# A change to a kernel

A Trainium2 kernel in raw Bass. Each change is traced through the code before it is run; then its result is given, and at the end why.

## The inputs

From the reference program:

~~~python
kernel_name = 'mk_gnn_preln_d2_gnn_r8_b52c8a'
~~~

The reference program's inputs, by name, type and shape:

~~~text
x: float32 [6250, 128]
src: int32 [106250]
dst: int32 [106250]
edge_attr_128: float32 [106250, 128]
edge_weight: float32 [106250]
L0_gnn_W_msg: float32 [384, 128]
L0_gnn_W_self: float32 [128, 128]
L1_gnn_W1_l: float32 [128, 128]
L1_gnn_b1_l: float32 [128]
L1_gnn_W1_r: float32 [128, 128]
L1_gnn_W2_l: float32 [128, 128]
L1_gnn_b2_l: float32 [128]
L1_gnn_W2_r: float32 [128, 128]
~~~

## The kernel

This version passes the check below. Parts that the changes do not touch are left out, as marked.

~~~python
import concourse.bass as bass
from concourse import mybir
from contextlib import ExitStack
F32 = mybir.dt.float32
F16 = mybir.dt.float16
FP8 = mybir.dt.float8e4
I32 = mybir.dt.int32
ALU = mybir.AluOpType
ACT = mybir.ActivationFunctionType
AX = mybir.AxisListType
X0, XP = 4, 8
HI_BY, LO_BY = "AAAAADD", "PPPPPDD"
# ... lines 13 to 18 left out
D = 5
SL = 128
HW = 64
OW = 76
STRAY = 30
STEP = 384
HSCALE = 4096.0
WSCALE = 256.0
# ... lines 27 to 33 stand in the diff
        self.g = -(-e // 512)
        self.ep = self.g * 512
        self.nt = self.g * 4
        self.nw = n // D
        self.wg = -(-self.nw // 128)
        self.hb = -(-(self.ep // 64) // 128)
        self.nh = -(-self.nw // HW)
        self.key = D * self.nb
        self.kx = self.key + D
        self.qg = groups
        assert n % (2 * D) == 0 and self.ep - e >= 128 and 2 * self.kx <= 512
        self.base, self.wid = [], []
        for g in range(self.g):
            u = min(1.0, (512 * g + 256) / e)
            half = min(OW // 2, round(8 + STRAY * n ** .5 / 79 * max(.2, 2 * (u * (1 - u)) ** .5)))
            self.wid.append(2 * half if g < self.g - 1 else OW)
            for j in range(4):
# ... lines 51 to 58 stand in the diff
        self.bank2 = {g: (max(self.base[4 * g], self.from2) - self.from2) // STEP for g in range(self.g2, self.g)}
        assert self.base[4 * self.g2] >= self.from2
    def windows(self, hh):
# ... lines 62 to 68 stand in the diff
        self.sem, self.n, self.ops, self.seen = sem, 0, [], {}
        self.at, self.cost = 0.0, cost
    def wait(self, *tokens):
        for t in tokens:
            if t is None:
                continue
            sem, v = t
            if self.seen.get(id(sem), 0) < v:
                self.seen[id(sem)] = v
                self.ops.append(lambda e, sem=sem, v=v: e.wait_ge(sem, v))
                self.at = max(self.at, self.due.get((id(sem), v), 0.0) + 0.1)
    def run(self, f, cost=None):
        self.at += cost or self.cost
        self.ops.append(f)
    def mark(self, f, cost=None):
        self.n += 1
        self.at += cost or self.cost
        self.due[id(self.sem), self.n] = self.at
        self.ops.append(lambda e: f(e).then_inc(self.sem, 1))
        return (self.sem, self.n)
    def dma(self, f, ds, cost=2.5):
        ds.n += 16
        self.at += self.cost
        self.due[id(ds.sem), ds.n] = self.at + cost
        self.ops.append(lambda e: f(e).then_inc(ds.sem, 16))
        return (ds.sem, ds.n)
class DmaSem:
    def __init__(self, sem):
        self.sem, self.n = sem, 0
class Steps:
    def __init__(self, rounds):
        self.rounds = rounds
        self.ops = {x: [] for x in ("SP", "PO", "AC", "PE", "DV")}
    def do(self, engine, f, after=None, then=None):
        ops = self.ops[engine]
        if after is not None:
            link, n = after
            ops.append(lambda e, i: e.wait_ge(link, n))
# ... lines 107 to 112 left out
def general_path(nc, T, S, out, sem, M, P):
    NB, NP, NT = S.nb, S.np, S.nt
    rows = NP + 128
    acc = [nc.dram_tensor(f"acc{i}_d", [rows, w], F32).ap() for i, w in enumerate((258, 128, 128))]
    x1_d, h0_d, h1_d, h2_d = (nc.dram_tensor(n, [NP, 128], F32).ap() for n in ("x1_d", "h0g_d", "h1_d", "h2g_d"))
# ... lines 118 to 128 left out
    L = Steps(1)
# ... lines 130 to 138 left out
    L.do("SP", lambda e, i: e.sem_inc(go, 1), (stored, 48))
# ... lines 140 to 143 left out
        L.do("PO", lambda e, i: e.sem_clear(po_dma))
        L.do("PO", lambda e, i: e.sem_inc(then, 1))
    def edges(table, a, first):
        w = 258 if first else 128
        L = Steps(NT)
        tile = lambda v, i: v[ds(i * 128, 128), :]
        L.do("SP", lambda e, i: e.dma_start(coli[:, 0:1], tile(src_r, i)), (go, 1), (to_po, 16))
        L.do("SP", lambda e, i: e.dma_start(coli[:, 1:2], tile(dst_r, i)), None, (to_po, 16))
        L.do("SP", lambda e, i: e.dma_start(col[:, 0:1], tile(ew_r, i)), None, (to_po, 16))
        L.do("SP", lambda e, i: e.dma_start(drow, dst_c[:, ds(i * 128, 128)].to_broadcast([128, 128])), None, (to_po, 16))
        if first:
            L.do("SP", lambda e, i: e.dma_start(msg[:, 128:256], tile(T["ea"], i)), None, (to_po, 16))
# ... lines 156 to 158 left out
        L.do("DV", lambda e, i: e.tensor_copy(col[:, 1:2], coli[:, 1:2]), (gathered, 1), (dv, 1))
        L.do("DV", lambda e, i: e.tensor_scalar(eq, drow, col[:, 1:2], 0.0, ALU.is_equal, ALU.add,
                                                accum_out=rsum[:, 257:258]), (dv, 1), (dv, 1))
        L.do("DV", lambda e, i: e.scalar_tensor_tensor(junk, drow, col[:, 1:2], low, ALU.is_equal, ALU.mult,
                                                       accum_out=col[:, 2:3]), (dv, 1), (dv, 1))
        L.do("DV", lambda e, i: e.tensor_tensor(col[:, 3:4], dummy, col[:, 1:2], ALU.subtract), (dv, 1), (dv, 1))
        L.do("DV", lambda e, i: e.scalar_tensor_tensor(col[:, 4:5], col[:, 2:3], 0.5, col[:, 3:4], ALU.is_gt, ALU.mult),
             (dv, 1), (dv, 1))
        L.do("DV", lambda e, i: e.tensor_tensor(coli[:, 2:3], col[:, 4:5], col[:, 1:2], ALU.add), (dv, 1),
             (dv, 1) if first else (eq_pe, 1))
        if first:
            L.do("DV", lambda e, i: e.tensor_scalar(eqw, eq, col[:, 0:1], None, ALU.mult), (dv, 1), (eq_pe, 1))
            L.do("PE", lambda e, i: e.matmul(P["PA"][:, 0:257], eqw, msg[:, 0:257], start=True, stop=True), (eq_pe, 1), (sums, 1))
            L.do("DV", lambda e, i: e.tensor_copy(rsum[:, 0:257], P["PA"][:, 0:257]), (sums, 1), (dv_po, 1))
        else:
            L.do("PE", lambda e, i: e.matmul(P["PA"][:, 0:128], eq, msg[:, 0:128], start=True, stop=True), (eq_pe, 1), (sums, 1))
            L.do("DV", lambda e, i: e.tensor_copy(rsum[:, 0:128], P["PA"][:, 0:128]), (sums, 1), (dv_po, 1))
# ... lines 176 to 180 left out
    W, bb, idn = M["W"], M["bb"], M["idn"]
# ... lines 182 to 187 left out
        L.do("DV", lambda e, i: e.tensor_copy(tT[:, 0:128 * m], P["PA"][:, 0:128 * m]), (pe, 1), (dv_pe, 1))
# ... lines 189 to 195 left out
        L.do("DV", lambda e, i: e.tensor_scalar(s1[:, 8:9], s1[:, 7:8], 1e-5, None, ALU.add), (dv, 1), (dv_ac, 1))
        L.do("AC", lambda e, i: e.activation(s1[:, 9:10], s1[:, 8:9], ACT.Sqrt), (dv_ac, 1), (ac_dv, 1))
        L.do("DV", lambda e, i: e.reciprocal(s1[:, 10:11], s1[:, 9:10]), (ac_dv, 1), (dv, 1))
        L.do("DV", lambda e, i: e.tensor_scalar(s1[:, 11:12], s1[:, 10:11], by, None, ALU.mult), (dv, 1), (dv, 1))
        L.do("DV", lambda e, i: e.scalar_tensor_tensor(s1[:, 12:13], s1[:, 6:7], -1.0, s1[:, 11:12], ALU.mult, ALU.mult),
             (dv, 1), (dv_ac, 1))
        L.do("AC", lambda e, i: e.activation(o, v, ACT.Relu, bias=s1[:, 12:13], scale=s1[:, 11:12]), (dv_ac, 1), then)
    L = Steps(NB)
    L.do("SP", lambda e, i: e.dma_start(nX, blk(T["x"], i)), (go, 1), (to_dv, 16))
    L.do("DV", lambda e, i: e.sem_inc(dv, 1), (to_dv, 16))
    normed(L, nX, o2, 1.0, (ac_sp, 1))
    L.do("SP", lambda e, i: e.dma_start(blk(h0_d, i), o2), (ac_sp, 1), (stored, 16))
    L.do("SP", lambda e, i: e.sem_inc(go, 1), (stored, 16))
    loops.append(L)
    edges(h0_d, acc[0], True)
    L = Steps(NB)
# ... lines 212 to 214 left out
    L.do("DV", lambda e, i: e.tensor_scalar(o1, nH, nA[:, 256:257], None, ALU.mult), (to_dv, 48), (dv_pe, 1))
    turned(L, (nA[:, 0:128], nA[:, 128:256], o1, nH), (W["WJ"], W["WE"], W["WI"], W["WS"]), (sums, 1))
    L.do("DV", lambda e, i: e.tensor_tensor(o1, P["PB"][:, 0:128], nX, ALU.add), (sums, 1), (dv, 1))
# ... lines 218 to 220 left out
    L.do("SP", lambda e, i: e.sem_inc(go, 1), (stored, 32))
    loops.append(L)
    def conv(a, h_d, wl, wr, by, bias):
        L = Steps(NB)
        L.do("SP", lambda e, i: e.dma_start(nA[:, 0:128], blk(a, i)), (go, 1), (to_dv, 16))
        L.do("SP", lambda e, i: e.dma_start(nA[:, 256:258], acc[0][ds(i * 128, 128), 256:258]), None, (to_dv, 16))
        L.do("SP", lambda e, i: e.dma_start(nX, blk(x1_d, i)), None, (to_dv, 16))
        L.do("SP", lambda e, i: e.dma_start(nH, blk(h_d, i)), None, (to_dv, 16))
        L.do("DV", lambda e, i: e.tensor_scalar(s1[:, 0:1], nA[:, 257:258], 1.0, None, ALU.max), (to_dv, 64), (dv, 1))
        L.do("DV", lambda e, i: e.reciprocal(s1[:, 1:2], s1[:, 0:1]), (dv, 1), (dv, 1))
        L.do("DV", lambda e, i: e.tensor_scalar(o2, nA[:, 0:128], s1[:, 1:2], by, ALU.mult, ALU.mult), (dv, 1), (dv_pe, 1))
        turned(L, (o2, nH), (wl, wr), (sums, 1))
        L.do("DV", lambda e, i: e.tensor_tensor(o1, P["PB"][:, 0:128], bias, ALU.add), (sums, 1), (dv, 1))
# ... lines 234 to 240 stand in the diff
    edges(h2_d, acc[2], False)
    L = conv(acc[2], h2_d, W["W2L"], W["W2R"], 1.0, bb[:, 1, :])
    L.do("DV", lambda e, i: e.tensor_reduce(s1[:, 2:3], o1, AX.X, ALU.max, negate=True), (dv, 1), (dv_ac, 1))
    L.do("AC", lambda e, i: e.activation(o2, o1, ACT.Exp, bias=s1[:, 2:3], accum_out=s1[:, 3:4]), (dv_ac, 1), (ac, 1))
    L.do("AC", lambda e, i: e.activation(s1[:, 4:5], s1[:, 3:4], ACT.Ln), (ac, 1), (ac_dv, 1))
    L.do("DV", lambda e, i: e.tensor_tensor(s1[:, 5:6], s1[:, 4:5], s1[:, 2:3], ALU.subtract), (ac_dv, 1), (dv, 1))
    L.do("DV", lambda e, i: e.scalar_tensor_tensor(o2, o1, s1[:, 5:6], nX, ALU.subtract, ALU.add), (dv, 1), (dv_sp, 1))
    L.do("SP", lambda e, i: e.dma_start(blk(out, i), o2), (dv_sp, 1), (stored, 16))
    L.do("SP", lambda e, i: e.sem_inc(go, 1), (stored, 16))
    L = Steps(1)
# ... lines 251 to 253 left out
def gnn_kernel(nc, T, S, out):
    NB, NP, G, NT, WG, HB = S.nb, S.np, S.g, S.nt, S.wg, S.hb
    KEY, KX, NH, NW = S.key, S.kx, S.nh, S.nw
    ctx = ExitStack()
    with ctx:
        def sb(name, shape, dt=F32):
            return ctx.enter_context(nc.sbuf_tensor(name, shape, dt))
        def sem(name):
            return ctx.enter_context(nc.semaphore(name))
        def dsem(name):
            return DmaSem(sem(name))
        h0_d = nc.dram_tensor("h0_d", [NP, 256], F16).ap()
        h2_d = nc.dram_tensor("h2_d", [NP, 256], F16).ap()
        sdw_d = nc.dram_tensor("sdw_d", [HB * 128 * 64, 3], I32).ap()
        cs_d = nc.dram_tensor("cs_d", [2, WG * 128 * D], F32).ap()
        c_d = nc.dram_tensor("c_d", [NH, 128, NB * HW * D], FP8).ap()
        xs = sb("xs", [128, NB, 128])
        agg = sb("agg", [128, NP])
        h0b = agg[:, :].bitcast(F16).rearrange("p (b f) -> p b f", f=256)
        h0 = agg[:, :].bitcast(F16).rearrange("p (b a f) -> p a b f", a=2, f=128)
        R = sb("R", [128, NB, 128])
        h1r = sb("h1r", [128, NB * 128])
        h1 = h1r[:, :].bitcast(F16).rearrange("p (a b f) -> p a b f", a=2, f=128)
        EAN, ESN, GAN, OHN, QN = 3, 3, 16, 3, 3
# ... lines 278 to 280 left out
        at = 0
# ... lines 282 to 289 left out
        CW = (NB + 1) * HW * D
        cbr = sb("cbr", [128, CW // 2])
        cb = cbr[:, :].bitcast(FP8)
# ... lines 293 to 326 left out
        zero16 = sb("zero16", [128, 128], F16)
        any16 = c16[:, 0:512]
# ... lines 329 to 338 stand in the diff
        rest = h1r[:, 384 * WG:NB * 128] if NB >= 3 * WG else sb("rest", [128, 97 * HB + 1])[:, :]
        before = rest[:, 0:64 * HB].bitcast(I32).rearrange("p (i s) -> p i s", s=64)
        dif = rest[:, 64 * HB:64 * HB + (65 * HB + 1) // 2].bitcast(F16)[:, 0:65 * HB].rearrange("p (i s) -> p i s", s=65)
        W = sb("W", [128, 8, 128])
        WI, WS, WJ, WE, W1L, W1R, W2L, W2R = (W[:, i, :] for i in range(8))
        bcol = sb("bcol", [128, 1])
        brow = sb("brow", [1, 2, 128])
        bb = sb("bb", [128, 2, 128])
# ... lines 347 to 349 left out
        HT = sb("HT", [128, 2, 512])
# ... lines 351 to 361 left out
        inv = sb("inv", [128, 2, NB])
# ... lines 363 to 372 left out
        P = {n: ctx.enter_context(nc.psum_tensor(n, [128, 512], F32)) for n in names}
        free = dict.fromkeys(names)
        Queue.due = {}
        PE, DV, AC, PO, SP = (Queue(sem("s_" + n), c) for n, c in (
            ("pe", .23), ("dv", .2), ("ac", .42), ("po", 1.04), ("sp", .06)))
        def mm(o, l, r, start, stop):
            return lambda e: e.matmul(o, l, r, start=start, stop=stop, skip_group_check=True)
        LATER = (None, 0)
        held, tasks = set(), []
        SPAN = .15
        def start(g, favour):
            tasks.append([favour, g, next(g)])
# ... lines 385 to 538 left out
            t_last = free["PC0"] = DV.mark(lambda e: e.tensor_copy(lastb, P["PC0"][:, 0:G]), .3)
# ... lines 540 to 626 left out
        d_ga = [dsem(f"d_ga{i}") for i in range(GAN)]
        t_eh, t_ga, t_oh, t_l0 = {}, {}, {}, {}
        PRODUCTS = ((0, 0), (0, 1), (1, 0), (1, 1))
        def split_hi(g):
            AC.wait(t_ea[g], t_mix, t_l0[4 * (g - ESN) + 3] if g >= ESN else None)
# ... lines 632 to 638 left out
        def gather(t):
            if t >= GAN:
                PO.wait(t_l0[t - GAN])
# ... lines 642 to 647 left out
        def onehot(g):
            w = S.wid[g]
            DV.wait(t_w16, t_IK, t_l0[4 * (g - OHN) + 3] if g >= OHN else None)
# ... lines 651 to 656 left out
        def tile(t):
            g, j = t // 4, t % 4
            k = S.bank[g]
            if t == 0 or (j == 0 and S.bank[g - 1] != k):
                PE.wait(free["PA"])
# ... lines 662 to 668 stand in the diff
            PE.wait(t_oh[g])
            for bank, v, ready in (("PA", (ga[:, t % GAN, 0:128], ga[:, t % GAN, 128:256]), t_ga[t]),
# ... lines 671 to 679 left out
        def quad(i):
# ... lines 681 to 683 left out
            PE.wait(t_id16, t_h0[piece_of[b1 - 1]], free["PM1"])
# ... lines 685 to 696 left out
            PE.wait(t_qht[i], t_wsc, free["PM0"], free["PV0"])
# ... lines 698 to 708 left out
            t_q0 = free["PM0"] = DV.mark(lambda e: e.tensor_tensor(x4, P["PM0"][:, 0:128 * m], x4, ALU.add), .6)
# ... lines 710 to 717 left out
        t_prep = {}
# ... lines 719 to 783 left out
        d_cs = dsem("d_cs")
# ... lines 785 to 798 left out
        def turn_counts():
            PE.wait(t_cs, free["PM0"])
# ... lines 801 to 803 left out
        def keep_counts():
            DV.wait(t_prep["cT"])
# ... lines 806 to 814 stand in the diff
            t_base[b] = DV.mark(lambda e: e.scalar_tensor_tensor(
                xs[:, b, :], R[:, b, :], sw[:, b:b + 1], xs[:, b, :], ALU.mult, ALU.add), .26)
# ... lines 817 to 846 left out
        def powers_turned(t):
            PE.wait(t, t_cst, free["PM1"])
# ... lines 849 to 855 stand in the diff
            t_prep["w1"] = (t1, t2)
# ... lines 857 to 864 left out
        n_prod, half_built = [(0, 0, 0)], []
        t_c, t_cst_half, t_ring, t_used = {}, {}, {}, {}
        d_cb = [dsem(f"d_cb{i}") for i in range(2)]
        t_row, t_made = {}, {}
        quads = [(hh, w, min(w + 4, S.windows(hh))) for hh in range(NH) for w in range(0, S.windows(hh), 4)]
# ... lines 870 to 872 left out
        def count_quad(i):
# ... lines 874 to 877 left out
            DV.wait(t_rk[w0 // 128], t_ring.get(i - QN), t_cst)
# ... lines 879 to 883 left out
        def count_quads():
# ... lines 885 to 889 left out
        def keep_counts_of(hh, w, bank, t):
# ... lines 891 to 893 left out
            else:
                AC.wait(t_cst_half[hh - 2], t_row[hh - 2], t_used.get(hh - 2))
# ... lines 896 to 904 left out
        def count_products():
# ... lines 906 to 929 left out
        def row_check(hh):
            yield DV, lambda: [t_c[hh]], []
# ... lines 932 to 941 stand in the diff
            a = AC.mark(lambda e: e.activation(AT[:, k % 2, :], P["PA"][:, :], ACT.Copy))
# ... lines 943 to 945 left out
        def turn(h, bl, tH, bank, ring):
# ... lines 947 to 957 left out
            AC.wait(t, t_ht[ring], t_prep["j"])
            t_turned[ring] = free[bank] = AC.mark(lambda e: e.activation(HT[:, ring, 0:128 * m], P[bank][:, 0:128 * m], ACT.Copy))
            held.discard(bank)
# ... lines 961 to 966 stand in the diff
                    PE.run(f)
# ... lines 968 to 973 stand in the diff
            free[bank] = DV.mark(lambda e: e.tensor_tensor(
                R[:, bl[0]:bl[-1] + 1, :], P[bank][:, 0:128 * len(bl)].rearrange("p (b f) -> p b f", f=128),
                bb[:, j, :].unsqueeze(1).to_broadcast([128, len(bl), 128]), ALU.add), .47)
# ... lines 977 to 983 stand in the diff
            yield DV, lambda: [t_prep.get("sw", LATER), *[t for b in bl for t in t_quad.get(b // 4, [LATER])]], []
            for b in bl:
                add_hi(b)
            yield PE, lambda: [*t_ev[k], free["PM0"]], ["PM0"]
# ... lines 988 to 997 stand in the diff
                        PE.run(f)
# ... lines 999 to 1001 left out
            DV.wait(t_X[k], *[t_base[b] for b in bl])
            t = free["PM0"] = DV.mark(lambda e: e.tensor_tensor(xk, P["PM0"][:, 0:128 * m], xk, ALU.add), .47)
# ... lines 1004 to 1011 left out
            t1 = DV.mark(lambda e: e.tensor_scalar(sd[:, b0:b1], mv[:, b0:b1, 1], 1e-5, None, ALU.add), .08)
            yield AC, lambda: [t1], []
            AC.wait(t1)
# ... lines 1015 to 1029 left out
            if b1 > XB:
                yield AC, lambda: [], [f"S{2 * per}", f"S{2 * per + 1}"]
                held.difference_update((f"S{2 * per}", f"S{2 * per + 1}"))
                for i in (0, 1):
                    AC.wait(ring_free.get(2 * per + i))
                    DV.wait(ring_free.get(2 * per + i))
            AC.wait(t, t_prep["turn"], t_prep["j"])
            hi = h1[:, 0, b0:b1, :].rearrange("p b f -> p (b f)")
            lo = h1[:, 1, b0:b1, :].rearrange("p b f -> p (b f)")
# ... lines 1039 to 1048 left out
        t_T = {}
        ring_free = {}
# ... lines 1051 to 1061 stand in the diff
        def load_part(gi, hh, s):
            q0, q1 = S.qg[gi]
            wd = S.width(hh)
            half = s // per
            SP.wait(t_cst_half[hh], ring_free.get(s))
            for h in (NH - 1, NH - 2):
                if h % 2 == half:
# ... lines 1069 to 1083 stand in the diff
        accs = ["PV0"]
        t_aggfree = [None]
        done_blocks = [0]
        conv_todo = [(gi, hh) for gi in range(LAST + 1) for hh in range(NH)]
        def conv1_choice():
            if t_aggfree[0] is None:
                return None
# ... lines 1091 to 1113 stand in the diff
                def needs():
                    pick[0] = conv1_choice()
# ... lines 1116 to 1119 left out
                gs, hh, s, tl, o = pick[0]
                for gi in gs:
# ... lines 1122 to 1148 stand in the diff
            while not loading[0]:
                pick = [None]
# ... lines 1151 to 1157 stand in the diff
                    return [] if late else [LATER] if pick[0] is None else [t_cst_half[pick[0][1]]]
                yield SP, needs, [f"S{2 * per + n % 2}"]
# ... lines 1160 to 1164 left out
                gi, hh = pick[0]
                q0, q1 = S.qg[gi]
                wd = S.width(hh)
                o = spare[s - 2 * per][:, 0:(q1 - q0) * wd]
                SP.wait(t_cst_half[hh], ring_free.get(s), t_prep["turn"], t_prep["j"])
# ... lines 1170 to 1202 stand in the diff
        fetched, loading = {}, [False]
        def conv1_sum(hh, bank, t, gs):
            wd = S.width(hh)
            c = agg[:, HW * D * hh:HW * D * hh + wd]
# ... lines 1207 to 1265 stand in the diff
        def batch(hh):
            a = 0 if hh == 0 else HW * D * hh // 128
            z = NB if hh == NH - 1 else HW * D * (hh + 1) // 128
            return list(range(a, z))
        t_Y, t_hi, t_h2, t_lo, t_h2d = {}, {}, {}, {}, {}
        d_h2 = dsem("d_h2")
        Tb = [v[:, i, 0:384] for v in (AT, BT) for i in (0, 1)]
# ... lines 1273 to 1307 stand in the diff
                h2_d.rearrange("(b p) f -> p b f", p=128)[:, bl[0]:bl[-1] + 1, :],
                l0[:, 128 * bl[0]:128 * bl[-1] + 128].bitcast(F16).rearrange("p (b f) -> p b f", f=256)), d_h2)
# ... lines 1310 to 1316 stand in the diff
            yield from self_term(bl, hh % 2, "PB", W2R, 1)
        t_yb = {}
        d_l2 = [dsem(f"d_l2{i}") for i in range(2)]
# ... lines 1320 to 1322 left out
        def load_half(hh):
            wd = S.width(hh)
# ... lines 1325 to 1328 left out
            SP.wait(t_cst_half[hh])
            for i in range(s * per, s * per + per):
                SP.wait(ring_free.get(i))
            for h in (NH - 1, NH - 2):
                if h % 2 == s:
                    SP.wait(t_cst_half[h], t_row[h], t_used.get(h))
            o = cb[:, s * CW:s * CW + NB * wd]
            load2[hh] = (SP.dma(lambda e: e.dma_start(o, c_d[hh, :, 0:NB * wd]), d_l2[s], 8.0 if hh < 2 else 5.0), o)
        def conv2_half(hh):
            wd = S.width(hh)
# ... lines 1339 to 1352 left out
        def conv2_out(hh, bank, t, c, wd, last):
            yield AC, lambda: [t, t_yb.get(last, LATER)], []
            AC.wait(t, t_yb[last])
# ... lines 1356 to 1358 left out
        d_o = [dsem(f"d_o{i}") for i in range(2)]
# ... lines 1360 to 1364 left out
        d_g2 = [dsem(f"d_g2{i}") for i in range(GA2)]
# ... lines 1366 to 1368 left out
        last_conv1 = [None]
        def gathers2():
            yield PO, lambda: [t_h2d.get(hh, LATER) for hh in range(NH)] + [last_conv1[0] or LATER], []
            PO.wait(max(t_h2d.values(), key=lambda t: t[1]), last_conv1[0])
# ... lines 1373 to 1376 left out
        def gather2(t):
            PO.wait(t_m2.get(t - GA2))
# ... lines 1379 to 1386 stand in the diff
                DV.wait(t_m2.get(old))
                t_oh2[g] = equal(oh2[:, g % (GA2 // 4), 0:S.wid[g], :], g)
        def tiles2():
            for t in range(T2, NT):
# ... lines 1391 to 1396 left out
                if new:
                    PE.wait(free[bank], last_conv1[0])
                    PE.run(mm(P[bank][:, :], zero16[:, :], any16, True, False))
                at = S.base[t] - S.from2 - STEP * j
# ... lines 1401 to 1406 left out
        def sums2(j, bank, t):
# ... lines 1408 to 1410 left out
            AC.wait(t, t_yb[c1 // 128 - 1])
# ... lines 1412 to 1503 left out
            t = free["PM1"] = DV.mark(lambda e: e.tensor_copy(flag_f[:, 0:5], P["PM1"][0:1, 0:5]))
# ... lines 1505 to 1571 left out
        ends = {max(g for g in range(G) if S.bank[g] == k): k for k in range(NK)}
# ... lines 1573 to 1599 left out
        def edge_loads():
            for g in range(EAN, G):
# ... lines 1602 to 1613 stand in the diff
        for n, (bl, sums) in enumerate(batch2()):
            start(node2(n, bl, sums), .4)
# ... lines 1616 to 1618 left out
        SP.wait(*t_st.values())
        g1, g2 = xs[:, :, :].rearrange("p b f -> p (b f)"), agg[:, :]
        places = {}
        at = 0
# ... lines 1623 to 1625 left out
        at = 0
# ... lines 1627 to 1633 left out
        loops = general_path(nc, T, S, out, sem, places, P)
        ends_ = [(q.sem, q.n) for q in (PE, DV, AC, PO)] + [t_st[0], t_st[1]]
# ... lines 1636 to 1680 left out
    A = {"x": rows(x, S.np), "ea": rows(edge_attr_128, S.ep)}
# ... lines 1682 to 1686 left out
    before = np.concatenate([np.zeros_like(b64[:1]), b64[:-1]])
    fill = lambda a: rows(a, S.hb * 128 * 64)
    for k, a in (("blocks", b64), ("before", before), ("src_b", fill(A["src"])), ("ew_b", fill(A["ew"]))):
        A[k] = np.ascontiguousarray(a.reshape(S.hb, 128, 64).transpose(1, 0, 2))
# ... lines 1691 to 1706 left out
    S = FULL
    A = arrays_of(S, **{k: _np.asarray(v) for k, v in inputs.items()})
    nc = _bacc.Bacc("TRN2", target_bir_lowering=False, num_devices=1)
    arrays, T = {}, {}
# ... lines 1711 to 1713 left out
        T[name] = nc.dram_tensor(f"in_{name}_dram", a.shape, _mybir.dt.from_np(a.dtype), kind="ExternalInput").ap()
# ... lines 1715 to 1718 left out
~~~

## The check

Each version is built for the chip and then run in the instruction-level simulator with its race detector on. The run must end, and the outputs must be finite and agree with the reference within bounds. A version can fail by a data race, a semaphore race, a deadlock, NaN or inf, wrong values, a read of memory that it has not written, or a refusal by the build. The simulator fills memory that was never written with NaN and refuses most reads of bytes that still belong to an earlier tile.

## Change 1, to the kernel above

~~~diff
--- before.py
+++ after.py
@@ -27,7 +27,7 @@
 ESCALE = 64.0
 WMAX = 65504.0 / WSCALE
 class Shape:
-    def __init__(self, n, e, groups, dense):
+    def __init__(self, n, e, groups, dense, starts):
         self.n, self.e = n, e
         self.nb = -(-n // 128)
         self.np = self.nb * 128
@@ -51,8 +51,13 @@
                 mid = min(round((512 * g + 128 * j + 64) * n / e), n)
                 lo = max(0, min(mid - half, self.np - 2 * half))
                 self.base.append(lo if g < self.g - 1 else self.np - OW)
-        self.bank = [self.base[4 * g] // STEP for g in range(self.g)]
-        assert all(self.base[4 * g + 3] + self.wid[g] - STEP * self.bank[g] <= 512 for g in range(self.g))
+        self.starts, self.nk = starts + [self.np], len(starts)
+        self.bank = [max(k for k in range(self.nk) if starts[k] <= self.base[4 * g]) for g in range(self.g)]
+        assert all(x % 128 == 0 for x in starts) and all(z - a <= STEP for a, z in zip(starts, self.starts[1:]))
+        assert all(self.base[4 * g + 3] + self.wid[g] <= self.starts[self.bank[g] + 1] + (128 if self.bank[g] < self.nk - 1 else 0)
+                   for g in range(self.g))
+        self.late = (self.nb - 3, self.nb - 2, self.nb - 1)
+        assert starts[-3:] == [128 * b for b in self.late] and groups[-1][1] == self.late[0]
         self.dense = dense
         self.g2 = min(g for g in range(self.g) if self.base[4 * g + 3] + self.wid[g] > 128 * dense)
         self.from2 = 128 * dense - 128
@@ -62,7 +67,8 @@
         return min(HW, self.nw - HW * hh)
     def width(self, hh):
         return D * self.windows(hh)
-FULL = Shape(6250, 106250, [(0, 6), (6, 12), (12, 18), (18, 24), (24, 30), (30, 33), (33, 39), (39, 42), (42, 45), (45, 48), (48, 49)], 37)
+FULL = Shape(6250, 106250, [(0, 6), (6, 12), (12, 18), (18, 24), (24, 30), (30, 33), (33, 39), (39, 42), (42, 45), (45, 46)],
+             37, [*range(0, 5760, 384), 5760, 5888, 6016, 6144])
 class Queue:
     due = {}
     def __init__(self, sem, cost):
@@ -234,7 +240,7 @@
         loops.append(L)
         return L
     edges(h1_d, acc[1], False)
-    L = conv(acc[1], h1_d, W["W1L"], W["W1R"], 1.0 / HSCALE, bb[:, 0, :])
+    L = conv(acc[1], h1_d, W["W1L"], W["W1R"], 1.0, bb[:, 0, :])
     L.do("DV", lambda e, i: e.tensor_scalar(o2, o1, 0.0, None, ALU.max), (dv, 1), (dv_sp, 1))
     L.do("SP", lambda e, i: e.dma_start(blk(h2_d, i), o2), (dv_sp, 1), (stored, 16))
     L.do("SP", lambda e, i: e.sem_inc(go, 1), (stored, 16))
@@ -329,10 +335,12 @@
         ones = sb("ones", [128, 128])
         heads = sb("heads_s", [128, HB], I32)
         hs = sb("hs", [128, HB])
-        rT = sb("rT", [128, 128 * WG], F16)
-        kT = sb("kT", [128, 128 * WG], F16)
-        ohr = sb("ohr", [128, QN, 128, 4], F16)
-        ohk = sb("ohk", [128, QN, KX, 4], F16)
+        rk = sb("rk", [128, QN * 512 + QN * 4 * KX + 256 * WG], F16)[:, :]
+        ohr = rk[:, 0:QN * 512].rearrange("p (n r w) -> p n r w", n=QN, w=4)
+        ohk = rk[:, QN * 512:QN * 512 + QN * 4 * KX].rearrange("p (n k w) -> p n k w", n=QN, w=4)
+        rT, kT = (rk[:, QN * 512 + QN * 4 * KX + 128 * WG * i:][:, 0:128 * WG] for i in (0, 1))
+        TAIL = NH * HW * D
+        tails = [rk.bitcast(FP8)[:, 0:TAIL], rk.bitcast(FP8)[:, TAIL:2 * TAIL], cb[:, 2 * CW - TAIL:2 * CW]]
         AT = sb("AT", [128, 2, 512])
         BT = sb("BT", [128, 2, 512])
         blocks = BT[:, :, :].rearrange("p a k -> p (a k)")[:, 0:64 * HB].bitcast(I32).rearrange("p (i s) -> p i s", s=64)
@@ -662,7 +670,7 @@
                 PE.run(mm(P["PA"][:, :], zero16[:, :], any16, True, False))
                 PE.wait(free["PB"])
                 PE.run(mm(P["PB"][:, :], zero16[:, :], any16, True, False))
-            at = S.base[t] - STEP * k
+            at = S.base[t] - S.starts[k]
             last = t == NT - 1 or (j == 3 and S.bank[g + 1] != k)
             w = S.wid[g]
             hi, lo = (oh[:, g % OHN, a, 0:w, j] for a in (0, 1))
@@ -806,9 +814,7 @@
             t = DV.mark(lambda e: e.tensor_scalar(inv[:, 0, :], P["PM0"][:, 0:NB], 1.0, None, ALU.max))
             t_prep["sw"] = free["PM0"] = DV.mark(lambda e: e.tensor_copy(sw[:, :], P["PM0"][:, 64:64 + NB]))
             DV.wait(t)
-            t = DV.mark(lambda e: e.reciprocal(inv[:, 1, :], inv[:, 0, :]))
-            DV.wait(t)
-            t_prep["inv"] = DV.mark(lambda e: e.tensor_scalar(inv[:, 0, :], inv[:, 1, :], 1.0 / HSCALE, None, ALU.mult))
+            t_prep["inv"] = DV.mark(lambda e: e.reciprocal(inv[:, 1, :], inv[:, 0, :]))
         t_base = {}
         def add_hi(b):
             DV.wait(t_prep["sw"], *t_quad[b // 4])
@@ -849,7 +855,7 @@
             t_prep["sT"] = PE.mark(mm(P["PM1"][:, 0:128], ones[:, :], diag, True, True))
         def scaled_weights():
             DV.wait(t_prep["sT"])
-            t1 = DV.mark(lambda e: e.tensor_tensor(W1L, W1L, P["PM1"][:, 0:128], ALU.mult))
+            t1 = DV.mark(lambda e: e.scalar_tensor_tensor(W1L, W1L, 1.0 / HSCALE, P["PM1"][:, 0:128], ALU.mult, ALU.mult))
             t2 = DV.mark(lambda e: e.scalar_tensor_tensor(W1R, W1R, 1.0 / HSCALE, P["PM1"][:, 0:128], ALU.mult, ALU.mult))
             t = free["PM1"] = DV.mark(lambda e: e.tensor_tensor(
                 brow[:, 0, :], brow[:, 0, :], P["PM1"][0:1, 0:128], ALU.mult))
@@ -932,10 +938,10 @@
             DV.wait(t_c[hh], t_row.get(hh - 1))
             t_row[hh] = DV.mark(lambda e: e.tensor_scalar(junk[:, 0:S.width(hh)], built(hh)[:, NB, :], 15.0, 0.0,
                                                           ALU.is_gt, ALU.add, accum_out=rmax[:, hh:hh + 1]), .4)
-        NK = S.bank[-1] + 1
+        NK = S.nk
         t_ev, t_X, t_h1, t_Hfree, t_R = {}, {}, {}, [None, None], {}
         def step_blocks(k):
-            return list(range(3 * k, NB if k == NK - 1 else min(NB, 3 * k + 3)))
+            return list(range(S.starts[k] // 128, S.starts[k + 1] // 128))
         def step_evac(k, last_tile):
             assert k == 0 or k - 1 in t_X
             AC.wait(t_l0[last_tile], t_X.get(k - 1), t_prep["over"][0])
@@ -961,6 +967,9 @@
         def self_term(bl, ring, bank, w, j):
             yield PE, lambda: [t_turned[ring], free[bank], t_prep.get("w", LATER)], [bank]
             PE.wait(t_turned[ring], free[bank], t_prep["w"], t_cst)
+            late = j == 0 and bl[0] in S.late
+            if late:
+                PE.run(mm(P[bank][:, 256:384], HT[:, ring, 0:128], W1L, True, True))
             for i, b in enumerate(bl):
                 f = mm(P[bank][:, 128 * i:128 * i + 128], HT[:, ring, 128 * i:128 * i + 128], w, True, True)
                 if b != bl[-1]:
@@ -968,6 +977,15 @@
             t = PE.mark(f)
             t_ht[ring] = t
             held.discard(f"HT{ring}")
+            if late:
+                b, = bl
+                hi, lo = h1[:, 0, b, :], h1[:, 1, b, :]
+                yield AC, lambda: [t], []
+                AC.wait(t)
+                t_late = AC.mark(lambda e: e.activation(hi, P[bank][:, 256:384], ACT.Copy), .23)
+                yield DV, lambda: [t_late], []
+                DV.wait(t_late)
+                t_g[b] = DV.mark(lambda e: e.tensor_tensor(lo, P[bank][:, 256:384], hi, ALU.subtract), .2)
             tb = t_base.get(bl[-1]) if j == 0 else t_T.get(bl[-1])
             yield DV, lambda: [t], []
             DV.wait(t, tb)
@@ -977,7 +995,7 @@
             held.discard(bank)
             for b in bl:
                 t_R[j, b] = free[bank]
-        t_turned = {}
+        t_turned, t_g = {}, {}
         def step(k):
             bl = step_blocks(k)
             b0, b1, m = bl[0], bl[-1] + 1, len(bl)
@@ -988,10 +1006,11 @@
             PE.wait(*t_ev[k], free["PM0"], t_wsc)
             for i, b in enumerate(bl):
                 o = P["PM0"][:, 128 * i:128 * i + 128]
-                at = 128 * b - STEP * k
+                at = 128 * b - S.starts[k]
                 ops = [(AT[:, k % 2, at:at + 128], WJ), (BT[:, k % 2, at:at + 128], WE)]
                 if i == 0 and k > 0:
-                    ops += [(AT[:, (k - 1) % 2, STEP:STEP + 128], WJ), (BT[:, (k - 1) % 2, STEP:STEP + 128], WE)]
+                    over = S.starts[k] - S.starts[k - 1]
+                    ops += [(AT[:, (k - 1) % 2, over:over + 128], WJ), (BT[:, (k - 1) % 2, over:over + 128], WE)]
                 for j, (l, r) in enumerate(ops):
                     f = mm(o, l, r, j == 0, j == len(ops) - 1)
                     if b != bl[-1] or j < len(ops) - 1:
@@ -1051,11 +1070,8 @@
         d_cl = [dsem(f"d_cl{i}") for i in range(10)]
         LAST = len(S.qg) - 1
         big = max(z - a for a, z in S.qg) * HW * D
-        TAIL = (S.qg[LAST][1] - S.qg[LAST][0]) * HW * D
-        per = min(4, (CW - NH * TAIL) // big)
+        per = min(4, (CW - TAIL) // big)
         assert per > 1
-        ends1 = cb[:, 2 * CW - NH * TAIL:2 * CW].rearrange("p (h k) -> p h k", k=TAIL)
-        d_tail = dsem("d_tail")
         XB = NB - -(-big // 256)
         spare = [h1r[:, :].bitcast(FP8)[:, 256 * (NB * a + XB):256 * (NB * a + NB)] for a in (0, 1)]
         t_agg = {}
@@ -1069,15 +1085,15 @@
                     SP.wait(t_cst_half[h], t_row[h], t_used.get(h))
             o = cb[:, half * CW + (s % per) * big:half * CW + (s % per) * big + (q1 - q0) * wd]
             return s, SP.dma(lambda e: e.dma_start(o, c_d[hh, :, q0 * wd:q1 * wd]), d_cl[s]), o
-        def product(bank, h, th, o, q0, a, z, q1, wd, tload, n=None, begins=True, ends=True):
+        def product(bank, h, th, o, q0, a, z, q1, wd, tload, n=None):
             n = n or wd
             if a == q0:
-                PE.wait(tload, free[bank] if begins else None)
+                PE.wait(tload, free[bank])
             for q in range(a, z):
                 PE.wait(th[q])
                 r = o[:, (q - q0) * wd:(q - q0) * wd + n]
-                PE.run(mm(P[bank][:, 0:n], h[:, 0, q, :], r, begins and q == q0, False), n / 2.35e3)
-                f = mm(P[bank][:, 0:n], h[:, 1, q, :], r, False, ends and q == q1 - 1)
+                PE.run(mm(P[bank][:, 0:n], h[:, 0, q, :], r, q == q0, False), n / 2.35e3)
+                f = mm(P[bank][:, 0:n], h[:, 1, q, :], r, False, q == q1 - 1)
                 if q < z - 1:
                     PE.run(f, n / 2.35e3)
             return PE.mark(f, n / 2.35e3)
@@ -1091,23 +1107,19 @@
             if not loading[0]:
                 for hh in half_built:
                     if hh + 2 > n_prod[0][0]:
-                        gs = [gi for gi in range(LAST) if (gi, hh) in conv_todo and S.qg[gi][1] <= done_blocks[0]]
+                        gs = [gi for gi in range(LAST + 1) if (gi, hh) in conv_todo and S.qg[gi][1] <= done_blocks[0]]
                         while gs and gs[-1] - gs[0] >= len(gs):
                             gs.pop()
                         if gs:
                             q0, q1 = S.qg[gs[0]][0] * S.width(hh), S.qg[gs[-1]][1] * S.width(hh)
                             return gs, hh, None, t_c[hh], cb[:, (hh % 2) * CW + q0:(hh % 2) * CW + q1]
-            short = [x for x in conv_todo if x[0] == LAST and (LAST - 1, x[1]) not in conv_todo]
-            for x in short + conv_todo:
+            for x in conv_todo:
                 if x in fetched and S.qg[x[0]][1] <= done_blocks[0]:
-                    both = x[0] == LAST - 1 and done_blocks[0] == NB
-                    return ([LAST - 1, LAST] if both else [x[0]], x[1], *fetched[x])
+                    return [x[0]], x[1], *fetched[x]
             return None
         def conv1_stream():
             jobs = 0
             while conv_todo:
-                if done_blocks[0] == NB:
-                    accs[:] = ["PV0", "PV1", "PB"]
                 bank = accs[jobs % len(accs)]
                 jobs += 1
                 pick = [None]
@@ -1122,27 +1134,20 @@
                     conv_todo.remove((gi, hh))
                 if s is None:
                     held.add(f"C{hh % 2}")
-                both = LAST in gs and len(gs) > 1
-                q0, q1 = S.qg[gs[0]][0], S.qg[gs[-2 if both else -1]][1]
+                q0, q1 = S.qg[gs[0]][0], S.qg[gs[-1]][1]
                 for a in range(q0, q1, PIECE):
                     z = min(q1, a + PIECE)
                     if a > q0:
                         yield PE, lambda: [], []
-                    t = product(bank, h1, t_h1, o, q0, a, z, q1, S.width(hh), tl, ends=not both)
-                if both:
-                    _, tl, o = fetched[LAST, hh]
-                    q0, q1 = S.qg[LAST]
-                    t = product(bank, h1, t_h1, o, q0, q0, q1, q1, S.width(hh), tl, begins=False)
+                    t = product(bank, h1, t_h1, o, q0, a, z, q1, S.width(hh), tl)
                 if s is None:
                     t_used[hh] = t
                     held.discard(f"C{hh % 2}")
-                elif s >= 0:
+                else:
                     ring_free[s] = t
                     held.discard(f"S{s}")
                 if not conv_todo:
                     last_conv1[0] = t
-                if LAST - 1 in gs and gs[0] < LAST - 1:
-                    ahead[hh // 2] = False
                 start(conv1_sum(hh, bank, t, gs), .5)
         def early_loader():
             n = 0
@@ -1151,7 +1156,7 @@
                 def needs():
                     pick[0] = None
                     for x in conv_todo:
-                        if x[0] < LAST - 1 and S.qg[x[0]][1] <= done_blocks[0] and x not in fetched and x[1] + 2 <= n_prod[0][0]:
+                        if S.qg[x[0]][1] <= done_blocks[0] and x not in fetched and x[1] + 2 <= n_prod[0][0]:
                             pick[0] = x
                             break
                     late = loading[0] or done_blocks[0] + 2 * 3 > XB
@@ -1170,33 +1175,42 @@
                 fetched[pick[0]] = s, load_now(o, hh, q0 * wd, q1 * wd, d_cl[s]), o
         def load_now(o, hh, a, z, ds):
             return SP.dma(lambda e: e.dma_start(o, c_d[hh, :, a:z]), ds, 4.0)
-        def load_ends():
-            q0, q1 = S.qg[LAST]
-            SP.wait(*t_cst_half.values(), *t_row.values(), *t_used.values())
-            for h0, h1_ in ((0, NH - 1), (NH - 1, NH)):
-                wd = S.width(h0)
-                t = SP.dma(lambda e, h0=h0, h1_=h1_, wd=wd: e.dma_start(
-                    ends1[:, h0:h1_, 0:(q1 - q0) * wd],
-                    c_d[h0:h1_, :, q0 * wd:q1 * wd].rearrange("h p k -> p h k")), d_tail, 5.0)
+        d_tail = dsem("d_tail")
+        def load_tails():
+            nonlocal t_tail
+            yield SP, lambda: [LATER if n_prod[0][0] < NH else t_ring[len(quads) - 1], *[t_row.get(h, LATER) for h in range(NH)]], ["C0", "C1"]
+            held.difference_update(("C0", "C1"))
+            begun = t_ring[len(quads) - 1], *t_cst_half.values(), *t_row.values(), *t_used.values()
+            DV.wait(*begun)
+            for v in tails:
+                t_pad = DV.mark(lambda e, v=v: e.memset(v[:, S.n:].bitcast(F16), 0.0), .1)
+            SP.wait(*begun)
+            began = SP.at
             for hh in range(NH):
-                fetched[LAST, hh] = -1, t, ends1[:, hh, 0:(q1 - q0) * S.width(hh)]
+                wd = S.width(hh)
+                yield SP, lambda: [began + TGAP * hh], []
+                for q, v in zip(S.late, tails):
+                    t = SP.dma(lambda e, hh=hh, wd=wd, q=q, v=v: e.dma_start(
+                        v[:, HW * D * hh:HW * D * hh + wd], c_d[hh, :, q * wd:(q + 1) * wd]), d_tail, 4.0)
+            t_tail = (t, t_pad)
+        t_tail = None
+        TGAP = 4.0
         def loader():
             yield SP, lambda: [LATER if n_prod[0][0] < NH else None, *[t_row.get(h, LATER) for h in range(NH)]], ["C0", "C1"]
             held.difference_update(("C0", "C1"))
             accs[:] = ["PV0", "PV1"]
             loading[0] = True
             n = 0
-            load_ends()
             todo = [x for x in conv_todo if x not in fetched]
             for i, x in enumerate(todo):
-                s = n % (2 * per) if x[0] < LAST - 1 else (x[1] - NH) % (2 * per)
+                s = n % (2 * per)
                 n += 1
                 yield SP, lambda: [], [f"S{s}"]
                 fetched[x] = load_part(*x, s)
             yield SP, lambda: [], [f"S{j}" for j in range(per)]
             yield from load_half(0)
             yield SP, lambda: [last_conv1[0] or LATER, *[t_h2d.get(h, LATER) for h in range(NH)]], [f"S{j}" for j in range(per, 2 * per)]
-            SP.wait(last_conv1[0])
+            SP.wait(last_conv1[0], *t_Y.values())
             for hh in range(1, NH):
                 if HW * D * hh < 128 * S.dense:
                     yield from load_half(hh)
@@ -1207,59 +1221,44 @@
             p = P[bank][:, 0:wd]
             first = hh not in sums_begun
             sums_begun.add(hh)
-            anew = False
-            if gs[0] >= LAST - 1:
-                yield AC, lambda: [t, LATER if ahead[hh // 2] is None else ahead[hh // 2] or None], []
-                anew = ahead[hh // 2]
-                if anew:
-                    first = gs[0] == LAST - 1
-            sums = t_late if anew else t_agg
             if first:
                 yield AC, lambda: [t], []
-                AC.wait(t, anew or t_aggfree[0])
-                sums[hh] = free[bank] = AC.mark(lambda e: e.activation(c, p, ACT.Copy), .35)
+                AC.wait(t, t_aggfree[0])
+                t_agg[hh] = free[bank] = AC.mark(lambda e: e.activation(c, p, ACT.Copy), .35)
             else:
-                yield DV, lambda: [t, sums.get(hh, LATER)], [f"A{hh}"]
-                DV.wait(t, sums[hh])
-                sums[hh] = free[bank] = DV.mark(lambda e: e.tensor_tensor(c, p, c, ALU.add), .4)
+                yield DV, lambda: [t, t_agg.get(hh, LATER)], [f"A{hh}"]
+                DV.wait(t, t_agg[hh])
+                t_agg[hh] = free[bank] = DV.mark(lambda e: e.tensor_tensor(c, p, c, ALU.add), .4)
                 held.discard(f"A{hh}")
             held.discard(bank)
             sums_left[hh] -= len(gs)
-            if sums_left[hh] == 2:
-                t_early[hh] = sums[hh]
             if not sums_left[hh]:
-                t_sum[hh] = sums[hh]
-        t_sum, t_early, t_late, sums_left = {}, {}, {}, [len(S.qg)] * NH
+                t_sum[hh] = t_agg[hh]
+        t_sum, sums_left = {}, [len(S.qg)] * NH
         PIECE = 4
         sums_begun = set()
-        ahead = [None if len(S.qg) > 2 else False] * -(-NH // 2)
-        def node1_early(n):
-            pair = [hh for hh in (2 * n, 2 * n + 1) if hh < NH]
-            for i, hh in enumerate(pair):
-                bl = batch(hh)
-                bank = ("PC0", "PC1")[hh % 2]
-                yield PE, lambda: [] if ahead[n] is False else [
-                    *[t_early.get(h, LATER) for h in pair], *[t_R.get((0, b), LATER) for b in bl], free[bank], t_aggfree[0] or LATER], [bank]
-                if ahead[n] is False:
-                    held.discard(bank)
-                    return
-                PE.wait(*[t_early[h] for h in pair], free[bank], t_aggfree[0], t_prep["w"])
-                for j, b in enumerate(bl):
-                    f = mm(P[bank][:, 128 * j:128 * j + 128], agg[:, 128 * b:128 * b + 128], W1L, True, True)
-                    if b != bl[-1]:
-                        PE.run(f)
-                t = PE.mark(f)
-                if i == len(pair) - 1:
-                    ahead[n] = t
-                yield DV, lambda: [t], []
-                DV.wait(t, t_prep["inv"])
-                for j, b in enumerate(bl):
-                    DV.wait(t_R[0, b])
-                    t_R[0, b] = DV.mark(lambda e, j=j, b=b, bank=bank: e.scalar_tensor_tensor(
-                        R[:, b, :], P[bank][:, 128 * j:128 * j + 128], inv[:, 0, b:b + 1], R[:, b, :],
-                        ALU.mult, ALU.add), .27)
-                free[bank] = t_R[0, bl[-1]]
-                held.discard(bank)
+        def node1_early(hh):
+            bl = batch(hh)
+            bank = ("PC0", "PC1")[hh % 2]
+            yield PE, lambda: [t_sum.get(hh, LATER), t_sum.get(max(0, hh - 1), LATER), t_aggfree[0] or LATER,
+                               *[t_R.get((0, b), LATER) for b in bl], free[bank]], [bank]
+            PE.wait(t_sum[hh], t_sum.get(hh - 1), free[bank], t_aggfree[0], t_prep["w"])
+            for j, b in enumerate(bl):
+                f = mm(P[bank][:, 128 * j:128 * j + 128], agg[:, 128 * b:128 * b + 128], W1L, True, True)
+                if b != bl[-1]:
+                    PE.run(f)
+            t = PE.mark(f)
+            for b in bl:
+                t_yb[b] = t
+            yield DV, lambda: [t], []
+            DV.wait(t, t_prep["inv"])
+            for j, b in enumerate(bl):
+                DV.wait(t_R[0, b])
+                t_R["e", b] = DV.mark(lambda e, j=j, b=b: e.scalar_tensor_tensor(
+                    R[:, b, :], P[bank][:, 128 * j:128 * j + 128], inv[:, 1, b:b + 1], R[:, b, :],
+                    ALU.mult, ALU.add), .27)
+            free[bank] = t_R["e", bl[-1]]
+            held.discard(bank)
         def clear_agg():
             DV.wait(t_h0d, t_qht[NQ - 1])
             t_aggfree[0] = DV.mark(lambda e: e.memset(agg[:, S.n:NP], 0.0)) if NP > S.n else t_qht[NQ - 1]
@@ -1273,35 +1272,41 @@
         def node1(hh):
             bl = batch(hh)
             m = len(bl)
-            bank = ("PM0", "PA")[hh % 2]
-            yield PE, lambda: [t_sum.get(hh, LATER), t_sum.get(max(0, hh - 1), LATER), t_aggfree[0], free[bank], t_ev.get(NK - 1, [LATER])[0]], [bank, f"T{hh % 4}"]
-            PE.wait(t_sum[hh], t_sum.get(hh - 1), t_aggfree[0], free[bank], t_prep["w"])
+            bank = ("PA", "PB", "PM0")[hh % 3]
+            yield PE, lambda: [*[t_g.get(q, LATER) for q in S.late], free[bank], t_ev.get(NK - 1, [LATER])[0], *(t_tail or [LATER])], [bank, f"T{hh % 4}"]
+            PE.wait(*[t_g[q] for q in S.late], free[bank], *t_tail)
             for i, b in enumerate(bl):
-                f = mm(P[bank][:, 128 * i:128 * i + 128], agg[:, 128 * b:128 * b + 128], W1L, True, True)
-                if b != bl[-1]:
-                    PE.run(f)
-            t_Y[hh] = PE.mark(f)
-            for b in bl:
-                t_yb[b] = t_Y[hh]
-            yield DV, lambda: [t_Y[hh], *[t_R.get((0, b), LATER) for b in bl]], []
-            DV.wait(t_Y[hh], t_X[NK - 1], t_prep["inv"], t_lo.get(hh - 4))
+                ops = [(q, a) for q in S.late for a in (0, 1)]
+                for n, (q, a) in enumerate(ops):
+                    f = mm(P[bank][:, 128 * i:128 * i + 128], tails[q - S.late[0]][:, 128 * b:128 * b + 128], h1[:, a, q, :],
+                           n == 0, n == len(ops) - 1)
+                    if b != bl[-1] or n < len(ops) - 1:
+                        PE.run(f, .06)
+            t = t_Y[hh] = PE.mark(f, .06)
+            yield DV, lambda: [t, *[t_R.get(("e", b), LATER) for b in bl]], []
+            DV.wait(t, t_X[NK - 1], t_prep["inv"], t_lo.get(hh - 4))
             Tk = Tb[hh % 4]
             for i, b in enumerate(bl):
-                DV.wait(t_R[0, b])
+                DV.wait(t_R["e", b])
                 t_T[b] = DV.mark(lambda e, i=i, b=b: e.scalar_tensor_tensor(
-                    Tk[:, 128 * i:128 * i + 128], P[bank][:, 128 * i:128 * i + 128], inv[:, 0, b:b + 1], R[:, b, :],
+                    Tk[:, 128 * i:128 * i + 128], P[bank][:, 128 * i:128 * i + 128], inv[:, 1, b:b + 1], R[:, b, :],
                     ALU.mult, ALU.add), .27)
-            free[bank] = t_T[bl[-1]]
+            t = free[bank] = t_T[bl[-1]]
             held.discard(bank)
             hi, lo = (h2[:, a, bl[0]:bl[-1] + 1, :] for a in (0, 1))
             T3 = Tk[:, 0:128 * m].rearrange("p (b f) -> p b f", f=128)
-            yield AC, lambda: [t_T[bl[-1]], t_l0[NT - 1]], []
-            AC.wait(t_T[bl[-1]], t_l0[NT - 1])
-            AC.run(lambda e: e.activation(hi, T3, ACT.Relu))
-            t = AC.mark(lambda e: e.activation(T3, T3, ACT.Relu))
-            yield PO, lambda: [t], []
-            PO.wait(t)
-            t_lo[hh] = PO.mark(lambda e: e.tensor_tensor(lo, T3, hi, ALU.subtract), .75)
+            yield AC, lambda: [t, t_l0[NT - 1]], []
+            AC.wait(t, t_l0[NT - 1])
+            t1 = AC.mark(lambda e: e.activation(hi, T3, ACT.Relu), .1 + .1 * m)
+            if PO.at + .52 * m < DV.at + LOD * m:
+                t = AC.mark(lambda e: e.activation(T3, T3, ACT.Relu), .1 + .1 * m)
+                yield PO, lambda: [t], []
+                PO.wait(t)
+                t_lo[hh] = PO.mark(lambda e: e.tensor_tensor(lo, T3, hi, ALU.subtract), .52 * m)
+            else:
+                yield DV, lambda: [t1], []
+                DV.wait(t1)
+                t_lo[hh] = DV.mark(lambda e: e.scalar_tensor_tensor(lo, T3, 0.0, hi, ALU.max, ALU.subtract), .06 + .13 * m)
             held.discard(f"T{hh % 4}")
             SP.wait(t_lo[hh])
             t_h2d[hh] = SP.dma(lambda e: e.dma_start(
@@ -1310,7 +1315,7 @@
             for b in bl:
                 t_h2[b] = t_lo[hh]
             start(self2(hh, bl), SELF2 - .01 * hh)
-        SELF2, GLAT, EARLY = .5, 6.0, .6
+        SELF2, GLAT, EARLY, LOD = .5, 6.0, .6, .5
         def self2(hh, bl):
             yield PE, lambda: [t_h2d.get(h, LATER) for h in range(NH)], []
             yield from turn(h2, bl, t_lo[hh], "PM1", hh % 2)
@@ -1379,8 +1384,8 @@
             t_g2[t] = PO.dma(lambda e: e.indirect_dma_start(
                 ga2[:, t % GA2, :], None, h2_d, bass.IndirectOffsetOnAxis(src_n[:, t:t + 1], 0)), d_g2[t % GA2], GLAT)
         def onehots2():
-            yield DV, lambda: [last_conv1[0] or LATER], []
-            DV.wait(last_conv1[0])
+            yield DV, lambda: [last_conv1[0] or LATER, t_Y.get(NH - 1, LATER)], []
+            DV.wait(last_conv1[0], *t_Y.values())
             for g in range(S.g2, G):
                 old = 4 * g + 3 - GA2
                 yield DV, lambda: [t_m2.get(old, LATER) if old >= T2 else None], []
@@ -1602,12 +1607,11 @@
                 yield SP, lambda: [t_sp.get(g - EAN, LATER)], []
                 load_ea(g)
         for favour, g in ((3.0, tiles), (3.0, onehots), (3.0, splits), (3.0, gathers), (3.0, edge_loads), (.5, reach), (.5, quads_of_blocks), (.5, windows), (.3, window_counts),
-                          (.5, scaling), (.4, count_products), (.2, count_quads), (0, conv1_stream), (0, loader), (0, early_loader),
+                          (.5, scaling), (.4, count_products), (.2, count_quads), (0, conv1_stream), (0, loader), (0, early_loader), (.1, load_tails),
                           (0, make_flag)):
             start(g(), favour)
-        for n in range(len(ahead)):
-            start(node1_early(n), EARLY)
         for hh in range(NH):
+            start(node1_early(hh), EARLY)
             start(node1(hh), .8 - .01 * hh)
             if HW * D * hh < 128 * S.dense:
                 start(conv2_half(hh), -.01 * hh)
~~~

### Trace

1. Hunks in order.
 - `Shape`: new `starts`, `nk`, `bank`, `late`, asserts. `FULL`: 10 groups ending at block 46, 19 starts.
 - General path: factor 1/HSCALE becomes 1.0.
 - Buffers: `rT,kT,ohr,ohk` become views of `rk`; `tails` overlay `rk` and the end of `cb`.
 - `tile`, `step`: offsets come from `starts`.
 - `inv`: only the plain reciprocal; `W1L` takes 1/HSCALE.
 - `self_term`: late blocks form g = h1·W1L in columns 256:384, hi/lo written back into `h1`.
 - Ring: `per`, `product`, choice, stream and early loader simplified; `load_ends` removed, `load_tails` added.
 - `conv1_sum`, `node1_early`, `node1`: early part from `agg`, late part from tails; banks PA/PB/PM0; `lo` on PO or DV.
 - `loader`, `onehots2`: more waits. Start list: new tasks.

2. Shape numbers. n=6250, nb=49, np=6272, g=208, nw=1250, NH=20, kx=250, WG=10. `range(0,5760,384)` has 15 entries, the last 5376; with 5760, 5888, 6016, 6144, nk=19. Every gap is 384 or 128. late=(46,47,48), and `groups[-1][1]`=46, so both equalities hold. Within a group base grows by about 22.6 and wid is at most 76, so the spill past the next start is under 99, below 128. The last group has base 6196, wid 76, ending at 6272. Group 206 has half 14 and base about 6194, also within 6272. Groups advance by about 30 nodes, so each 128-node bank has some, and `ends` takes no empty max.

3. Does the overlap reach the right block? Step 16 has over=5888-5760=128 and reads `AT[:,1,128:256]`. A step after a 384 bank reads 384:512, as before. A spill below 128 columns touches only the next bank's first block. Own offset plus width is at most 384+99=483, within 512. The bank is opened by a 512-column zero matmul, so unused columns hold zeros.

4. `rk` size. QN*512=1536, QN*4*KX=3000, 256*WG=2560: 7096 fp16, 14192 bytes. TAIL=6400, two tails need 12800 bytes. The four views have the old sizes. The third tail is `cb[25600:32000]`. Ring: big=6*320=1920, per=min(4,9600//1920)=4, so half 1 reaches 16000+7680=23680, clear of 25600.

5. Is `rk` still in use when the tails arrive? `begun` contains `t_ring[len(quads)-1]`. `count_quad` waits `t_ring.get(i - QN)` before rebuilding a slot, so that token marks PE finishing quad i. Matmuls complete in program order by the Trainium skill's TensorE page, so the last token covers earlier quads, and the last quad was built from `rT/kT`. Both SP and DV wait `begun`. Other readers would stand in omitted lines.

6. Is half 1 of `cb` still in use? `load_tails` takes C0 and C1, and waits all stores, row checks and `t_used`. It does not set `loading[0]`, so could `conv1_choice` pick a half-built matrix afterwards? With n_prod[0][0]=20, `hh + 2 > n_prod[0][0]` admits only hh=19, in half 1. Its width is 170 and q1 is at most 46: 7820 bytes, below offset 9600 of the third tail. Disjoint. Stores are in `t_cst_half.values()`; that all 20 keys exist then rests on omitted lines.

7. Tail contents. hh 0..18 write 320 columns each, hh=19 writes 170: columns 0..6249. The memset covers 6250..6399, an even start and 75 fp16 words. Block 48 reads 6144..6271, all written. `d_tail` gets 60*16=960 and the only wait is for that final total; per the Trainium skill's DMA page the full count means everything landed. `*t_tail` also includes `t_pad`; the three memsets are in DV order and the last token covers them.

8. `yield SP, lambda: [began + TGAP * hh]` gives a float where other visible yields give tokens. Does the scheduler accept it? The scheduler stands in lines left out, so this stays open. The same holds for `t_ring[len(quads)-1]` existing once n_prod reaches NH.

9. Late g. For steps 16..18 bl has one block, so `b, = bl` fits. `HT` as stationary gives nodes×features: h1·W1L. The extra matmul and the W1R one use disjoint columns, each a complete start/stop group, so clearing bits loses nothing. ACT reads after `t`, DV reads after `t_late`, and `free[bank]` is a later DV token: no bank shared in time. Overwriting `h1`: the transposes producing `HT` precede `t` on PE, and conv1 products stop at q<46. Neither reads block 46 later.

10. Scale. h1 carries HSCALE. `agg` times W1L/HSCALE is unscaled, and `inv[:,1]` is the plain reciprocal. g is already unscaled, with the same `inv[:,1]`. The general path drops its factor to match the smaller W1L. Splitting g into fp16 hi and lo leaves only a small relative error. A count in fp8 as stationary with fp16 g gives targets×features, the layout of `R`. Other users of `inv[:,0]` would be in omitted lines.

11. Double counting? Blocks 0..45 come through `agg`, 46..48 through the tails. `sums_left`=10 and each job removes `len(gs)`. `node1_early(0)` waits `t_sum[0]`; (10) waits 10 and 9; (19) waits 19 and 18 plus `t_aggfree` for the cleared end. `R` is updated under `t_R["e",b]` and `node1` waits each such key on DV.

12. Banks in `node1`. hh=0 PA, 1 PB, 2 PM0, 19 PB. The yield needs `t_ev[NK-1]`, so evacuation tokens exist, and `PE.wait(free[bank])` is real. PB was dropped from `accs`, and `self2` takes it through `held`. T slots: hh and hh+4 share one; `DV.wait(t_lo.get(hh - 4))` covers both branches of `lo`.

13. The `lo` branch. DV computes max(T3,0)-hi after `t1`, equal to the POOL branch on relu(T3). T3 is not rewritten there. POOL touches only SBUF. `turn` and the store wait `t_lo[hh]`.

14. Overwrites after use. `load_half` reloads half 1 of `cb` only after `t_h2d` for all hh, so `t_Y.values()` is complete. `load_half(0)` stays below 15680. `onehots2` checks only `t_Y.get(NH - 1)` and then waits whatever `t_Y` holds; could 18 come later? 19 needs PB and T3, 18 needs PA and T2, so no shared bank or T slot orders them. Whether `oh2` covers a tail or late `h1` is in omitted lines; this remains a possible race, not an established one.

15. `agg` reuse by conv2: `t_yb` now comes from `node1_early`. Conv2 needs h2 of all blocks, hence every `node1`, hence every `t_R["e",b]` and every early matmul. Ordered.

16. Cycle check: tails wait on counts and earlier products, none of which needs a tail; `node1` waits tails and g; `load_half(1)` waits `node1`. No loop.

17. Weighing. No printed line yields a certain fault. The riskiest new access is the DMA of tails over `rk` and `cb`, closed by `SP.wait(*begun)` and hh=19 ending at 7820. Residual risks, in order: the `onehots2` race of step 14, then the float token of step 8. The forecast is a pass.

Verdict before the run: it passes the check (chance of passing: 70 in 100).

### Result

The version passed the check.

## Why change 1 passed

A near version failed with a data race:

~~~text
PsumBankConflict: PSUM bank conflict (core 0): Activation READ(PM0) and the earlier PE WRITE(PM0) both use PSUM bank 6, partitions 0-31, and nothing orders them: the earlier instruction is PE instruction #10358 and engine Activation is only synchronized with PE instructions through #10357.
Prior Instruction I-20595 :  PE Matmult out=[dt.float32@PM0_set:[[512, 128], [1, 128]]] in=[dt.float32@W_set+640:[[1024, 128], [1, 128]], dt.float32@HT_set+512:[[1024, 128], [1, 128]]] start_tensor_calc=True stop_tensor_calc=True tile_size=(128, 128) tile_position=(0, 0)  update:S[s_pe]++1
[cut]
~~~

From that version to this one (the hunks that bear on the fault; 7 others are left out):

~~~diff
--- before.py
+++ after.py
@@ -969,5 +970,5 @@
             late = j == 0 and bl[0] in S.late
             if late:
-                t_late = PE.mark(mm(P[bank][:, 256:384], HT[:, ring, 0:128], W1L, True, True))
+                PE.run(mm(P[bank][:, 256:384], HT[:, ring, 0:128], W1L, True, True))
             for i, b in enumerate(bl):
                 f = mm(P[bank][:, 128 * i:128 * i + 128], HT[:, ring, 128 * i:128 * i + 128], w, True, True)
@@ -980,6 +981,6 @@
                 b, = bl
                 hi, lo = h1[:, 0, b, :], h1[:, 1, b, :]
-                yield AC, lambda: [t_late], []
-                AC.wait(t_late)
+                yield AC, lambda: [t], []
+                AC.wait(t)
                 t_late = AC.mark(lambda e: e.activation(hi, P[bank][:, 256:384], ACT.Copy), .23)
                 yield DV, lambda: [t_late], []
~~~

The easiest place to break is `self_term` for a late block. Two matmuls write one PSUM bank: h1·W1L into `P[bank][:, 256:384]`, then the `W1R` term into columns 0:128. ScalarE then reads 256:384.

The columns are disjoint, but the rule goes by bank and 32-partition quadrant. The message applies it to bank 6, partitions 0-31, and the Trainium skill's PSUM page gives the same rule.

The near version marked the first matmul with `t_late = PE.mark(...)`, and ScalarE waited only for that. Its message says Activation is synchronized with PE through #10357, while #10358 writes PM0. That operand, `W_set+640`, is `W[:, 5, :]`, which is W1R, so #10358 is the second matmul. The reader is likely the hi copy, as the message does not print it.

Here the first matmul is `PE.run`, the mark `t` sits on the second, and `AC.wait(t)` puts both writes before the read. VectorE reads after `t_late`, the ScalarE mark, so the two readers do not overlap either. The `R` update that sets `free[bank]` follows on VectorE.

The third tail in `cb` is kept safe by `SP.wait(*begun)` and by `per = min(4, (CW - TAIL) // big)`: ring half 1 ends at byte 23680, and the tail starts at 25600. The later `load_half(1)` does reach over the tail, up to byte 31680, and is held back by `SP.wait(last_conv1[0], *t_Y.values())`.

On a chip. No chip run of this version is shown, and a pass in the simulator leaves that open.

The trace in hindsight. The forecast was right. Step 9 decided it: "ACT reads after `t`" and "no bank shared in time" name the ordering that the near version lacked, though step 17 ranked the tail DMA as riskier. The recounts hold: 19 starts, 14192 bytes in `rk`, 7820 against 9600, 75 fp16 words, 60 DMAs giving 960. Steps 5, 6, 8, 10 and 14 rested partly on left-out lines. The pass settles for this build the float in the yield of step 8, the existence of the tokens in steps 6 and 8, and the `onehots2` doubt of step 14, which the simulator did not report. Other schedules are not run.

To carry over. When a second matmul is added to a PSUM bank that another engine will read, check that the reader waits for the last matmul writing that bank and quadrant, even where the columns are disjoint.
